# A change to a kernel

A Trainium2 kernel in raw Bass. Each change is traced through the code before it is run; then its result is given, and at the end why.

## The inputs

From the reference program:

~~~python
kernel_name = 'mk_perceiver_d2_seqx_r8_5c90c6'
~~~

The reference program's inputs, by name, type and shape:

~~~text
x: float32 [64, 32, 128]
ctx_1024: float32 [64, 257, 128]
mask_Bx1x1xS2_ff0: float32 [64, 1, 1, 257]
L0_xattn_Wq: float32 [128, 128]
L0_xattn_bq: float32 [128]
L0_xattn_Wk: float32 [128, 128]
L0_xattn_bk: float32 [128]
L0_xattn_Wv: float32 [128, 128]
L0_xattn_bv: float32 [128]
L0_xattn_Wo: float32 [128, 128]
L0_xattn_bo: float32 [128]
L0_attn_phazor: float32 [128, 2]
L0_attn_phazor_init: float32 [128, 2]
L0_attn_last_conv_re: float32 [128]
L0_attn_last_conv_im: float32 [128]
L0_ffn_Wg: float32 [128, 16]
L0_ffn_bg: float32 [16]
L0_ffn_W1: float32 [16, 128, 512]
L0_ffn_b1: float32 [16, 512]
L0_ffn_W2: float32 [16, 512, 128]
L0_ffn_b2: float32 [16, 128]
L1_xattn_Wq: float32 [3, 128, 128]
L1_xattn_bq: float32 [128]
L1_xattn_Wk: float32 [3, 128, 128]
L1_xattn_bk: float32 [128]
L1_xattn_Wv: float32 [3, 128, 128]
L1_xattn_bv: float32 [128]
L1_xattn_Wo: float32 [128, 128]
L1_xattn_bo: float32 [128]
L1_attn_wq: float32 [128, 128]
L1_attn_bq: float32 [128]
L1_attn_wk: float32 [128, 128]
L1_attn_bk: float32 [128]
L1_attn_wv: float32 [128, 128]
L1_attn_bv: float32 [128]
L1_attn_wo: float32 [128, 128]
L1_attn_bo: float32 [128]
L1_ffn_q_w: float32 [1024, 128]
L1_ffn_k_w: float32 [1024, 128]
L1_ffn_v_w: float32 [64, 128, 128]
L1_ffn_o_w: float32 [64, 128, 128]
L1_ffn_sel_v_w: float32 [64, 128]
L1_ffn_sel_o_w: float32 [64, 128]
L1_ffn_route_scale: float32 [1]
~~~

## The kernel

This version passes the check below. Parts that the changes do not touch are left out, as marked.

~~~python
from contextlib import ExitStack
import math
import numpy as np
import concourse.bass as bass
from concourse import mybir
ALU = mybir.AluOpType
ACT = mybir.ActivationFunctionType
F32 = mybir.dt.float32
BF16 = mybir.dt.bfloat16
U32 = mybir.dt.uint32
AX_X = mybir.AxisListType.X
B = 64
L = 32
D = 128
S = 257
NH = 16
DH = D // NH
PT = 128
TPB = PT // L
NT = B // TPB
TOK = B * L
# ... lines 22 to 28 left out
NE = 16
CAP = -(-TOK // NE)
HID = 512
HC = HID // PT
EB = 4
# ... lines 34 to 71 left out
def wait_count(eng, sem, count):
    if isinstance(count, int) and count <= 0:
        return
    eng.wait_ge(sem, count)
# ... lines 76 to 79 left out
def tile_steps(eng, step, first=2, tail=2, count=NT):
    for i in range(first):
        step(i)
    with eng.Fori(first, count) as i:
# ... lines 84 to 86 left out
def clear_counts(nc, sems):
    nums = sorted(s.num for s in sems)
    runs = []
    for n in nums:
        if runs and runs[-1].stop == n:
            runs[-1] = range(runs[-1].start, n + 1)
        else:
            runs.append(range(n, n + 1))
    with nc.Block() as block:
        @block.gpsimd
        def _(pool):
# ... lines 98 to 105 stand in the diff
        w = ctx.enter_context(nc.sbuf_tensor(f"moments_{tag}", [PT, 8, NT], F32))
        sems = []
# ... lines 108 to 129 stand in the diff
                dve.wait_ge(moment_done, 2)
                nc.vector.tensor_scalar(mean, msum, 0.5, None, ALU.mult).then_inc(moment_done, 1)
                nc.vector.scalar_tensor_tensor(var, dif, 0.25, dif, ALU.mult, ALU.mult).then_inc(moment_done, 1)
                dve.wait_ge(moment_done, 3)
                nc.vector.tensor_scalar(vsum, vsum, 1.0 / D, EPS, ALU.mult, ALU.add).then_inc(moment_done, 1)
                dve.wait_ge(moment_done, 6)
                nc.vector.tensor_tensor(var, var, vsum, ALU.add).then_inc(moment_done, 1)
# ... lines 137 to 147 stand in the diff
                    act.wait_ge(turned, k + 1)
                    nc.scalar.activation(xnT[:, 4 * G * k:4 * G * (k + 1), :],
                                         st.psum[:, k % 2, :].rearrange("p (b l) -> p b l", l=L),
# ... lines 151 to 184 stand in the diff
    with ExitStack() as ctx:
        sb = lambda n, shape, dt=F32: ctx.enter_context(nc.sbuf_tensor("a_" + n, shape, dt))
        sems = []
        def sem(n):
            sems.append(ctx.enter_context(nc.semaphore("a_" + n)))
            return sems[-1]
        ctx_in = sb("ctx_in", [PT, 4, SF, D])
# ... lines 192 to 213 left out
        wq, wk, wv, wo = (st.w[n] for n in ("L0_xattn_Wq", "L0_xattn_Wk", "L0_xattn_Wv", "L0_xattn_Wo"))
        bk, bvc = st.col["L0_xattn_bk"], st.col["L0_xattn_bv"]
# ... lines 216 to 218 left out
        with nc.Block() as block:
            @block.sync
            def _(sp):
                sp.dma_start(left_in[:], st.ctx[:, S - 1, :]).then_inc(lload, 16)
                sp.dma_start(bv_row[:], st.dram["L0_xattn_bv"].rearrange("(o d) -> o d", o=1)).then_inc(lload, 16)
                sp.wait_ge(lload, 32)
            @block.gpsimd
            def _(pool):
                for c in (0, S + 1):
                    nc.gpsimd.memset(ctxT[:, :, c:c + 1], 0.0)
                pool.wait_ge(st.weights_in, st.weights_count)
                for h in range(HG):
                    nc.gpsimd.tensor_scalar(womask[:, h, :], wo, cst["head4"][:, h:h + 1], None, ALU.mult)
            @block.tensor
            def _(pe):
# ... lines 234 to 239 left out
                for k in range(4):
                    mm = nc.tensor.matmul(psum[0:NH, k, :], cst["head16"], lprod[:, 16 * k:16 * (k + 1), :],
# ... lines 242 to 276 left out
            def _(act):
                act.wait_ge(lsm, 2)
                nc.scalar.activation(lprob[:], lprob[:], ACT.Exp).then_inc(lsm, 1)
# ... lines 280 to 288 left out
        T_BANK, KV_BANK, O_BANK, A_BANK = 4, 5, 6, 7
        V_AT = SF * PT
        KV, SC, PV, OUT = 1, 2, 4, 2
        with nc.Block() as block:
            @block.sync
            def _(sp):
                def step(i):
                    for j in range(TPB):
                        n = TPB * i + j
                        if live(i, j, 0):
                            wait_count(sp, turned, n - 3)
                            sp.dma_start(ctx_in[:, j, :, :], st.ctx[n, 0:SF * PT, :].rearrange(
                                "(t p) d -> p t d", p=PT)).then_inc(load_done[j], 16)
                tile_steps(sp, step, 1, 0)
# ... lines 303 to 333 left out
            def _(pe):
                def step(i):
                    for j in range(TPB):
                        n = TPB * i + j
                        if live(i, j, 0):
                            pe.wait_ge(load_done[j], 16 * (i + 1))
                            wait_count(pe, ctxT_kept, n)
                            for t in range(SF):
                                mm = nc.tensor.transpose(psum[:, T_BANK, PT * t:PT * (t + 1)], ctx_in[:, j, t, :],
                                                         st.ident)
                            mm.then_inc(turned, 1)
                        if live(i, j, SC):
# ... lines 346 to 349 left out
                            for t in range(SF):
                                mm = nc.tensor.matmul(psum[:, 2 * ((j - SC) % 2) + t, :],
# ... lines 352 to 354 left out
                        if live(i, j, KV):
# ... lines 356 to 361 left out
                            for t in range(SF):
# ... lines 363 to 365 left out
                                mm = nc.tensor.matmul(to, cst["ones"][0:1, :], bv_row[:], start=False, stop=True)
# ... lines 367 to 428 left out
            def _(act):
                nc.scalar.preload_act_table(ACT.Exp)
                def step(i):
                    for j in range(TPB):
# ... lines 433 to 445 left out
                        if live(i, j, KV):
# ... lines 447 to 453 left out
                            nc.scalar.activation(kT[:, (j - KV) % 2], psum[:, KV_BANK, 0:SF * PT], ACT.Identity,
                                                 bias=bk).then_inc(kT_kept, 1)
# ... lines 456 to 467 left out
class ContextProjection:
    BANKS = 4
    KEEP = 1
    def __init__(self, nc, st, tag, first, count, ctx, per=4):
        self.nc, self.st, self.first, self.count, self.per = nc, st, first, count, per
        sb = lambda n, shape: ctx.enter_context(nc.sbuf_tensor(f"p_{n}_{tag}", shape, F32))
        self.sems = []
        def sem(n):
            self.sems.append(ctx.enter_context(nc.semaphore(f"p_{n}_{tag}")))
            return self.sems[-1]
# ... lines 478 to 492 left out
    def project(self, pe, i, j):
        if self.is_live(i, j):
# ... lines 495 to 498 left out
            for t in range(SF):
                for tap in range(3):
                    mm = nc.tensor.matmul(st.psum[:, bank, D * t:D * (t + 1)],
# ... lines 502 to 505 left out
            for tap in range(3):
                mm = nc.tensor.matmul(st.psum[:, bank + 1, 0:S], st.convw[:, 1, tap, :], self.ctxT[:, c, tap:tap + S],
# ... lines 508 to 531 left out
def long_convolution(nc, st):
    x, psum = st.x, st.psum
    with ExitStack() as ctx:
        sb = lambda n, shape, dt=F32: ctx.enter_context(nc.sbuf_tensor("b_" + n, shape, dt))
        sems = []
        def sem(n):
            sems.append(ctx.enter_context(nc.semaphore("b_" + n)))
            return sems[-1]
# ... lines 540 to 548 left out
        ph_in, mag2_done, act_done, scale_done, power_done, tap_done, turned, x_done = map(sem, (
            "ph_in", "mag2_done", "act_done", "scale_done", "power_done", "tap_done", "turned", "x_done"))
        ahead = ContextProjection(nc, st, "b", CONV_AHEAD[0], CONV_AHEAD[1], ctx)
        with nc.Block() as block:
            @block.sync
            def _(sp):
                for k, n in enumerate(("phazor", "phazor_init")):
                    sp.dma_start(ph[:, 2 * k:2 * k + 2], st.dram["L0_attn_" + n]).then_inc(ph_in, 16)
                for k, n in enumerate(("last_conv_re", "last_conv_im")):
                    sp.dma_start(ph[:, 4 + k:5 + k], st.dram["L0_attn_" + n].rearrange("(p o) -> p o", o=1)
                                 ).then_inc(ph_in, 16)
                ahead.run(sp, ahead.load)
                ahead.finish(sp)
            @block.scalar
            def _(act):
                act.wait_ge(mag2_done, 4)
                nc.scalar.activation(w[:, 3:4], w[:, 2:3], ACT.Sqrt).then_inc(act_done, 1)
                act.wait_ge(act_done, 1)
                nc.scalar.activation(w[:, 4:5], w[:, 3:4], ACT.Exp, scale=-1.0).then_inc(act_done, 1)
                ahead.run(act, ahead.keep)
            @block.vector
            def _(dve):
# ... lines 571 to 607 left out
                nc.vector.scalar_tensor_tensor(y[:], st.xnT, filt[:, 0:1],
                                               past[:].unsqueeze(1).broadcast_to([PT, B, L]),
                                               ALU.mult, ALU.add).then_inc(tap_done, 1)
                for j in range(1, L):
                    dve.wait_ge(tap_done, j)
                    nc.vector.scalar_tensor_tensor(y[:, :, j:L], st.xnT[:, :, 0:L - j], filt[:, j:j + 1], y[:, :, j:L],
                                                   ALU.mult, ALU.add).then_inc(tap_done, 1)
                for k in range(4):
                    dve.wait_ge(turned, k + 1)
                    xk = x[:, 4 * k:4 * (k + 1), :].rearrange("p t d -> p (t d)")
                    nc.vector.tensor_tensor(xk, xk, psum[:, k, :], ALU.add)
            @block.tensor
            def _(pe):
                ahead.run(pe, ahead.project)
                pe.wait_ge(tap_done, L)
                for k in range(4):
                    for j in range(4):
                        t = 4 * k + j
                        mm = nc.tensor.transpose(psum[:, k, PT * j:PT * (j + 1)],
                                                 y[:, TPB * t:TPB * (t + 1), :].rearrange("p b l -> p (b l)"), st.ident)
                    mm.then_inc(turned, 1)
        clear_counts(nc, sems + ahead.sems)
def routed_ffn(nc, st):
    x, xn, psum, cst = st.x, st.xn, st.psum, st.cst
    with ExitStack() as ctx:
        sb = lambda n, shape, dt=F32: ctx.enter_context(nc.sbuf_tensor("c_" + n, shape, dt))
        sems = []
# ... lines 635 to 640 stand in the diff
        bg = sb("bg", [PT, NE])
        b1 = sb("b1", [NE * HC, PT])
        b1T = sb("b1T", [PT, NE * HC])
        logit = sb("logit", [PT, NT, NE])
        cand = sb("cand", [PT, NT, NE])
        onehot = sb("onehot", [PT, NT, NE])
        before = sb("before", [PT, 2, NT, NE])
        r = sb("r", [PT, 10, NT])
        dst = sb("dst", [PT, NT], U32)
        src = sb("src", [PT, NT], U32)
        back = sb("back", [PT, NT, D])
        w1 = sb("w1", [PT, EB, HID])
        w2 = sb("w2", [PT, EB, HC, D])
        b2 = sb("b2", [1, EB, D])
        rows = sb("rows", [PT, EB, D])
        rowsT = sb("rowsT", [PT, EB, CAP])
        hT = sb("hT", [PT, EB, HC, CAP])
# ... lines 658 to 666 stand in the diff
            def _(sp):
                sp.dma_start(wg[:], st.dram["L0_ffn_Wg"]).then_inc(route_in, 16)
                sp.dma_start(bg[:], st.dram["L0_ffn_bg"].rearrange("(o e) -> o e", o=1).broadcast_to([PT, NE])
                             ).then_inc(route_in, 16)
                sp.dma_start(b1[:], st.dram["L0_ffn_b1"].rearrange("e (c p) -> (e c) p", p=PT)).then_inc(route_in, 16)
                sp.wait_ge(zeroed, 1)
                sp.dma_start(slots[0:NE * CAP, :].rearrange("(p r) d -> p r d", p=PT), back[:]
                             ).then_inc(zero_stored, 16)
                ahead.run(sp, ahead.load)
                ahead.finish(sp)
                sp.wait_ge(zero_stored, 16)
            @block.tensor
            def _(pe):
                pe.wait_ge(route_in, 48)
                nc.tensor.transpose(psum[:, 2, 0:NE * HC], b1[:], cst["ident"][0:NE * HC, 0:NE * HC]
                                    ).then_inc(b1_turned, 1)
                for t in range(NT):
                    mm = nc.tensor.matmul(psum[:, 0, NE * t:NE * (t + 1)], st.xnT_flat[:, PT * t:PT * (t + 1)], wg[:],
                                          start=True, stop=True)
                mm.then_inc(logits_done, 1)
                pe.wait_ge(route, 10)
                nc.tensor.matmul(psum[:, 1, 0:NT * NE], cst["upto"], onehot[:], start=True, stop=False)
                nc.tensor.matmul(psum[:, 1, 0:NT * NE], cst["ones"], before[:, 0], start=False, stop=True
                                 ).then_inc(count_done, 1)
                ahead.run(pe, ahead.project)
            @block.scalar
            def _(act):
                act.wait_ge(route, 4)
                nc.scalar.activation(logit[:], logit[:], ACT.Exp).then_inc(exp_done, 1)
                act.wait_ge(b1_turned, 1)
                nc.scalar.activation(b1T[:], psum[:, 2, 0:NE * HC], ACT.Copy)
                ahead.run(act, ahead.keep)
            @block.vector
            def _(dve):
# ... lines 701 to 736 left out
                dve.wait_ge(count_done, 1)
                ps = psum[:, 1, 0:NT * NE].rearrange("p (t e) -> p t e", e=NE)
                counted(nc.vector.tensor_tensor(cand[:], ps, onehot[:], ALU.mult))
                dve.wait_ge(route, 11)
                counted(nc.vector.tensor_reduce(count, cand[:], AX_X, ALU.add))
                dve.wait_ge(route, 12)
                counted(nc.vector.tensor_scalar(keep, count, float(CAP), None, ALU.is_le))
                counted(nc.vector.tensor_scalar(slot, first, -float(CAP), float(NE * CAP - 1), ALU.mult, ALU.add))
                dve.wait_ge(route, 14)
                counted(nc.vector.tensor_tensor(slot, slot, count, ALU.add))
                counted(nc.vector.tensor_tensor(gk, gate, keep, ALU.mult))
                dve.wait_ge(route, 16)
                counted(nc.vector.tensor_tensor(dstf, slot, cst["token_row"], ALU.subtract))
                counted(nc.vector.tensor_tensor(srcf, slot, keep, ALU.mult))
                dve.wait_ge(route, 18)
                counted(nc.vector.tensor_tensor(dstf, dstf, keep, ALU.mult))
                nc.vector.tensor_copy(src[:], srcf)
                dve.wait_ge(route, 19)
                counted(nc.vector.tensor_tensor(dstf, dstf, cst["token_row"], ALU.add))
                dve.wait_ge(route, 20)
                nc.vector.tensor_copy(dst[:], dstf).then_inc(dst_done, 1)
            @block.gpsimd
            def _(pool):
                pool.wait_ge(dst_done, 1)
                pool.wait_ge(zero_stored, 16)
                for t in range(NT):
                    nc.gpsimd.indirect_dma_start(
                        out=slots, out_offset=bass.IndirectOffsetOnAxis(ap=dst[:, t:t + 1], axis=0),
                        in_=xn[:, t, :], in_offset=None).then_inc(scattered, 16)
                pool.wait_ge(scattered, 16 * NT)
        clear_counts(nc, ahead.sems)
# ... lines 768 to 776 stand in the diff
        with nc.Block() as block:
            @block.sync
            def _(sp):
                def step(i):
                    for j in range(EB):
                        e = EB * i + j
                        if is_live(i, j, 0):
                            wait_count(sp, y_done, e - EB + 1)
# ... lines 785 to 787 left out
                            sp.dma_start(b2[:, j, :], st.dram["L0_ffn_b2"][bass.ds(e, 1), :]).then_inc(w_in[j], 16)
# ... lines 789 to 793 left out
            def _(act):
                def step(i):
                    for j in range(EB):
                        e = EB * i + j
                        if is_live(i, j, 0):
                            wait_count(act, turned, e - EB + 1)
                            act.dma_start(rows[:, j, :], slots[bass.ds(e * CAP, CAP), :]).then_inc(row_in[j], 16)
                        if is_live(i, j, HL):
                            m, c = e - HL, (j - HL) % EB
                            act.wait_ge(h_done, m + 1)
                            wait_count(act, y_done, m - EB + 1)
                            for k in range(HC):
                                a = nc.scalar.activation(hT[:, c, k, :], psum[:, 1 + c % 2, CAP * k:CAP * (k + 1)],
                                                         ACT.Relu, bias=b1T[:, bass.ds(m * HC + k, 1)])
                            a.then_inc(hT_kept, 1)
# ... lines 809 to 812 left out
            def _(pe):
                def step(i):
                    for j in range(EB):
# ... lines 816 to 820 left out
                        if is_live(i, j, HL):
# ... lines 822 to 825 left out
                            for k in range(HC):
                                mm = nc.tensor.matmul(psum[:, 1 + c % 2, CAP * k:CAP * (k + 1)],
# ... lines 828 to 858 left out
            def _(pool):
                def step(i):
                    for j in range(EB):
                        if is_live(i, j, YL):
                            m, c = EB * i + j - YL, (j - YL) % EB
                            pool.wait_ge(y_kept, m + 1)
                            pool.dma_start(answers[bass.ds(m * CAP, CAP), :], y[:, c, :]).then_inc(y_stored[c], 16)
                steps(pool, step)
                for c in range(2):
                    pool.wait_ge(y_stored[c], 16 * NE // EB)
        clear_counts(nc, ahead.sems)
        ahead.first, ahead.count, ahead.per = *GATHER_AHEAD, 4
        with nc.Block() as block:
            @block.sync
            def _(sp):
                ahead.run(sp, ahead.load)
                ahead.finish(sp)
            @block.scalar
            def _(act):
                ahead.run(act, ahead.keep)
            @block.tensor
            def _(pe):
                ahead.run(pe, ahead.project)
            @block.gpsimd
            def _(pool):
                for t in range(NT):
                    nc.gpsimd.indirect_dma_start(
                        out=back[:, t, :], out_offset=None, in_=answers,
                        in_offset=bass.IndirectOffsetOnAxis(ap=src[:, t:t + 1], axis=0)).then_inc(gathered, 16)
                pool.wait_ge(gathered, 16 * NT)
# ... lines 889 to 902 stand in the diff
        def sem(n):
            sems.append(ctx.enter_context(nc.semaphore("d_" + n)))
            return sems[-1]
        mask_dram = nc.dram_tensor("mask_parts_dram", (B, 3, S), BF16).ap()
        vleft_dram = nc.dram_tensor("vleft_dram", (B, HG, D), F32).ap()
        wo = st.w["L1_xattn_Wo"]
        wv = [st.convw[:, 2, t, :] for t in range(3)]
# ... lines 910 to 917 left out
        pre_in, mask_step, mask_stored, last_turned, last_kept, vleft_done, vleft_kept, vleft_stored, ones_done = map(
            sem, ("pre_in", "mask_step", "mask_stored", "last_turned", "last_kept", "vleft_done", "vleft_kept",
                  "vleft_stored", "ones_done"))
        with nc.Block() as block:
            @block.sync
            def _(sp):
                sp.dma_start(last_in[:], st.ctx[:, S - 2:S, :]).then_inc(pre_in, 16)
                sp.dma_start(mask[:], st.dram["mask_Bx1x1xS2_ff0"].rearrange("b o u s -> (b o u) s")
                             ).then_inc(pre_in, 16)
                sp.wait_ge(mask_step, 6)
                sp.dma_start(mask_dram, parts[:]).then_inc(mask_stored, 16)
                sp.wait_ge(vleft_kept, 1)
                sp.dma_start(vleft_dram, vleft[:]).then_inc(vleft_stored, 16)
                sp.wait_ge(mask_stored, 16)
                sp.wait_ge(vleft_stored, 16)
            @block.gpsimd
            def _(pool):
                nc.gpsimd.memset(ones3[:], 1.0)
                for h in range(HG):
                    nc.gpsimd.tensor_scalar(womask[:, h, :], wo, cst["head4"][:, h:h + 1], None, ALU.mult)
            @block.tensor
            def _(pe):
                pe.wait_ge(pre_in, 32)
                for r in range(2):
                    mm = nc.tensor.transpose(psum[:, 0, B * r:B * (r + 1)], last_in[:, r, :], cst["ident"][0:B, 0:B])
                mm.then_inc(last_turned, 1)
                nc.tensor.matmul(psum[0:1, 2, 0:D], st.col["L1_xattn_bv"], wo, start=True, stop=True)
                pe.wait_ge(last_kept, 1)
                for r in range(2):
                    mm = nc.tensor.matmul(psum[0:B, 1, 0:D], lastT[:, r, :], wv[r], start=(r == 0), stop=(r == 1))
                mm.then_inc(vleft_done, 1)
# ... lines 949 to 978 left out
        scale = sb("scale", [PT, 2, PT])
# ... lines 980 to 984 left out
        s_done, ntop_done, exp_done, turned, pT_kept = (
            [sem(f"{n}{a}") for a in range(2)] for n in ("s_done", "ntop_done", "exp_done", "turned", "pT_kept"))
        T_BANK, A_BANK, O_BANK = 4, 6, 7
# ... lines 988 to 990 left out
        with nc.Block() as block:
            @block.sync
            def _(sp):
                def step(i):
                    for j in range(TPB):
                        n = TPB * i + j
                        if live(i, j, 0):
                            wait_count(sp, pv_done, n - 3)
                            sp.dma_start(v[:, j, :], st.v_dram[n]).then_inc(load_done[j], 16)
                            sp.dma_start(vl[:, j, :], vleft_dram[n]).then_inc(load_done[j], 16)
                            sp.dma_start(mp[:, j, :], mask_dram[n]).then_inc(load_done[j], 16)
                steps(sp, step)
# ... lines 1003 to 1021 left out
            def _(pe):
                def step(i):
                    for j in range(TPB):
                        n = TPB * i + j
                        if live(i, j, 0):
# ... lines 1027 to 1029 left out
                            for a in range(2):
                                wait_count(pe, exp_done[a], n)
                                for g in range(HALF * a, HALF * (a + 1)):
                                    nc.tensor.matmul(psum[:, g, 0:S], qbd[:, j % 2, HG * g:HG * (g + 1), :].rearrange(
                                        "p h l -> p (h l)"), keys, start=True, stop=False)
                                    mm = nc.tensor.matmul(psum[:, g, 0:S], ones3[:], mp[:, j, :],
# ... lines 1036 to 1068 left out
                        if live(i, j, TL):
                            m, c = n - TL, (j - TL) % 2
                            for a in range(2):
                                pe.wait_ge(exp_done[a], m + 1)
                                wait_count(pe, pT_kept[a], m)
                                for g in range(HALF):
                                    for t in range(SF):
                                        at = PT * (SF * g + t)
                                        mm = nc.tensor.transpose(psum[:, T_BANK + a, at:at + PT],
# ... lines 1078 to 1126 left out
            def _(act):
                nc.scalar.preload_act_table(ACT.Exp)
                def step(i):
                    for j in range(TPB):
                        n = TPB * i + j
                        if j % 2 == 0 and live(i, j, NORM):
# ... lines 1133 to 1137 left out
                            nc.scalar.activation(scale[:], both, ACT.Copy).then_inc(scale_kept, 1)
                        if live(i, j, 0):
                            wait_count(act, turned_l, n - 1)
                            wait_count(act, inv_done, n - 1)
                            for a in range(2):
                                act.wait_ge(ntop_done[a], n + 1)
                                for g in range(HALF * a, HALF * (a + 1)):
                                    ins = nc.scalar.activation(prob[:, j % 2, g, :], psum[:, g, 0:S], ACT.Exp,
                                                               bias=ntop[:, j % 2, g:g + 1],
                                                               accum_out=total[:, j % 2, g:g + 1])
                                ins.then_inc(exp_done[a], 1)
                        if live(i, j, TL):
                            m, c = n - TL, (j - TL) % 2
                            act.wait_ge(turned[0], m + 1)
# ... lines 1152 to 1158 left out
        clear_counts(nc, sems)
def rope_self_attention(nc, st):
    psum, cst, x = st.psum, st.cst, st.x
    q, rk = st.qT, st.xn_flat
    with ExitStack() as ctx:
        sb = lambda n, shape, dt=F32: ctx.enter_context(nc.sbuf_tensor("e_" + n, shape, dt))
        sems = []
        def sem(n):
            sems.append(ctx.enter_context(nc.semaphore("e_" + n)))
            return sems[-1]
        raw = sb("raw", [PT, 2, TOK])
# ... lines 1170 to 1177 stand in the diff
        sin_part = sb("sin_part", [PT, 2, 512])
        with nc.Block() as block:
            @block.tensor
            def _(pe):
                for k in range(8):
                    wait_count(pe, sin_done, k - 3)
                    nc.tensor.matmul(psum[:, k % 4, :], cst["rotate"], raw[:, k // 4, 512 * (k % 4):512 * (k % 4 + 1)],
                                     start=True, stop=True).then_inc(rotated, 1)
                nc.tensor.matmul(psum[0:1, 4, 0:D], st.col["L1_attn_bv"], wo, start=True, stop=True
                                 ).then_inc(bias_done, 1)
            @block.gpsimd
            def _(pool):
                for k, to in enumerate((q[:], rk)):
                    nc.gpsimd.tensor_tensor(by_batch(to), by_batch(raw[:, k]), over_b(cst["cos"], B), ALU.mult
                                            ).then_inc(cos_done, 1)
                for h in range(HG):
                    nc.gpsimd.tensor_scalar(womask[:, h, :], wo, cst["head4"][:, h:h + 1], None, ALU.mult)
            @block.vector
            def _(dve):
                for k in range(8):
# ... lines 1198 to 1203 left out
                    nc.vector.tensor_tensor(to, to, sin_part[:, k % 2], ALU.add)
                dve.wait_ge(bias_done, 1)
                nc.vector.tensor_tensor(out_bias[:], psum[0:1, 4, 0:D], st.row["L1_attn_bo"], ALU.add)
# ... lines 1207 to 1225 left out
        with nc.Block() as block:
            @block.gpsimd
            def _(pool):
                def step(i):
                    for j in range(2):
                        if is_live(i, j, 0):
                            n = 2 * i + j
                            wait_count(pool, s_done, n - 1)
                            for b in range(TPB):
                                ins = nc.gpsimd.tensor_tensor(
# ... lines 1236 to 1241 left out
            def _(pe):
                def step(i):
                    for j in range(2):
                        n = 2 * i + j
                        if is_live(i, j, 0):
# ... lines 1247 to 1253 left out
                            for b in range(TPB):
                                mm = nc.tensor.matmul(psum[32 * b:32 * (b + 1), j, :], qs[:, j, L * b:L * (b + 1)],
                                                      kbd[:, j, b], start=True, stop=True, tile_position=(0, 32 * b))
                            mm.then_inc(s_done, 1)
                        if is_live(i, j, PV):
# ... lines 1259 to 1263 left out
                            for g in range(HG):
                                for b in range(TPB):
                                    mm = nc.tensor.matmul(
# ... lines 1267 to 1337 left out
def switch_head_ffn(nc, st):
    psum, cst, x = st.psum, st.cst, st.x
    with ExitStack() as ctx:
        sb = lambda n, shape, dt=F32: ctx.enter_context(nc.sbuf_tensor("f_" + n, shape, dt))
        sems = []
        def sem(n):
            sems.append(ctx.enter_context(nc.semaphore("f_" + n)))
            return sems[-1]
# ... lines 1346 to 1369 left out
                def _(sp):
                    sp.dma_start(sel[:, 0:HE], st.dram["L1_ffn_sel_v_wT"]).then_inc(sel_in, 16)
                    sp.dma_start(sel[:, HE:2 * HE], st.dram["L1_ffn_sel_o_wT"]).then_inc(sel_in, 16)
                    sp.dma_start(rs[:], st.dram["L1_ffn_route_scale"].rearrange("(o n) -> o n", o=1)
                                 .broadcast_to([PT, 1])).then_inc(sel_in, 16)
                    sp.dma_start(qw[:], st.dram["L1_ffn_q_wT"]).then_inc(w_in, 16)
                    sp.dma_start(kw[:], st.dram["L1_ffn_k_wT"]).then_inc(w_in, 16)
                    sp.dma_start(vw[:], st.dram["L1_ffn_v_w"].rearrange("e d p -> d e p")).then_inc(w_in, 16)
                    sp.dma_start(ow[:], st.dram["L1_ffn_o_w"].rearrange("e p d -> p e d")).then_inc(w_in, 16)
                @block.tensor
                def _(pe):
                    pe.wait_ge(sel_in, 48)
                    for t in range(NT):
                        nc.tensor.matmul(psum[:, t // 4, PT * (t % 4):PT * (t % 4 + 1)],
                                         st.xnT_flat[:, PT * t:PT * (t + 1)], sel[:], start=True, stop=True
                                         ).then_inc(logits_done, 1)
                @block.scalar
                def _(act):
                    for k in range(4):
                        act.wait_ge(logits_done, 4 * (k + 1))
                        nc.scalar.activation(st.xn_flat[:, 512 * k:512 * (k + 1)], psum[:, k, :], ACT.Sigmoid
                                             ).then_inc(prob_done, 1)
# ... lines 1392 to 1441 left out
        S_BANK = (5, 7)
        SC, VL, CL = 1, 8, 11
# ... lines 1444 to 1447 left out
        with nc.Block() as block:
            @block.tensor
            def _(pe):
                def step(i):
                    for k in range(PER):
# ... lines 1453 to 1481 left out
                        if is_live(i, k, SC):
# ... lines 1483 to 1488 left out
                            for b in range(TPB):
                                mm = nc.tensor.matmul(psum[32 * b:32 * (b + 1), S_BANK[par], L * h:L * (h + 1)],
# ... lines 1491 to 1573 left out
            def _(dve):
                over_k = lambda a: a.unsqueeze(2).broadcast_to([PT, FH, L])
                def step(i):
                    for k in range(PER):
# ... lines 1578 to 1587 left out
                        if is_live(i, k, CL):
# ... lines 1589 to 1595 left out
                            for f in range(2):
                                dve.wait_ge(o_done, 2 * n + f + 1)
                                for e in range(4 * f, 4 * (f + 1)):
                                    part = psum[:, O_BANK + f, D * (e % 4):D * (e % 4 + 1)]
                                    g = gate_o[:, FE * h + e:FE * h + e + 1]
                                    if h == 0 and f == 0:
                                        wait_count(dve, pair_done, 3 * t)
                                        ins = nc.vector.tensor_scalar(acc[:, e], part, g, None, ALU.mult)
                                    else:
                                        dve.wait_ge(o_weighed, FE * n + e - 3)
                                        ins = nc.vector.scalar_tensor_tensor(acc[:, e % 4], part, g, acc[:, e % 4],
# ... lines 1607 to 1632 left out
        clear_counts(nc, sems)
WEIGHTS = ["L0_xattn_Wq", "L0_xattn_Wk", "L0_xattn_Wv", "L0_xattn_Wo", "L1_xattn_Wo",
           "L1_attn_wqT", "L1_attn_wkT", "L1_attn_wvT", "L1_attn_woT"]
COLUMNS = ["L0_xattn_bq", "L0_xattn_bk", "L0_xattn_bv", "L1_xattn_bq", "L1_xattn_bk", "L1_xattn_bv",
           "L1_attn_bq", "L1_attn_bk", "L1_attn_bv"]
ROWS = ["L0_xattn_bo", "L1_xattn_bo", "L1_attn_bo"]
def perceiver(nc, ins, out, stop_after=6):
    with ExitStack() as ctx:
        sb = lambda n, shape, dt=F32: ctx.enter_context(nc.sbuf_tensor(n, shape, dt))
        st = State()
        st.dram = ins
        st.ctx = ins["ctx_1024"]
        st.v_dram = nc.dram_tensor("v_dram", (B, PT, SF * D), F32).ap()
        st.x = sb("x", [PT, NT, D])
        st.xn = sb("xn", [PT, NT, D])
        st.xn_flat = st.xn[:].rearrange("p t d -> p (t d)")
        st.xnT_pad = sb("xnT", [PT, B, L + 2])
        st.xnT_flat = st.xnT_pad[:].rearrange("p b l -> p (b l)")[:, 0:TOK]
        st.qT = sb("qT", [PT, TOK])
        st.psum = ctx.enter_context(nc.psum_tensor("psum", [PT, 8, 512], F32))
        consts = sb("consts", [PT, CONST_COLS])
        st.cst = {n: consts[:, a:b] for n, (a, b) in CONST_AT.items()}
        st.ident = st.cst["ident"]
        wall = sb("wall", [PT, len(WEIGHTS), D])
        st.w = {n: wall[:, k, :] for k, n in enumerate(WEIGHTS)}
        cols = sb("cols", [PT, len(COLUMNS)])
        st.col = {n: cols[:, k:k + 1] for k, n in enumerate(COLUMNS)}
# ... lines 1660 to 1665 stand in the diff
        stored = ctx.enter_context(nc.semaphore("stored"))
        st.weights_count = 16 * (len(WEIGHTS) + len(COLUMNS) + len(ROWS) + 1 + 3)
        with nc.Block() as block:
            @block.sync
            def _(sp):
                sp.dma_start(st.x[:], ins["x"].rearrange("(t b) l d -> (b l) t d", b=TPB)).then_inc(x_in, 16)
                for k, n in enumerate(WEIGHTS):
                    sp.dma_start(wall[:, k, :], ins[n]).then_inc(st.weights_in, 16)
# ... lines 1674 to 1680 stand in the diff
                for k, n in enumerate(COLUMNS):
                    act.dma_start(cols[:, k:k + 1], ins[n].rearrange("(p o) -> p o", o=1)).then_inc(st.weights_in, 16)
                for k, n in enumerate(ROWS):
                    act.dma_start(rows[:, k, :], ins[n].rearrange("(o d) -> o d", o=1)).then_inc(st.weights_in, 16)
# ... lines 1685 to 1693 stand in the diff
                long_convolution(nc, st)
            if stop_after >= 3:
# ... lines 1696 to 1705 stand in the diff
            switch_head_ffn(nc, st)
        with nc.Block() as block:
            @block.sync
            def _(sp):
                sp.dma_start(out.rearrange("(t b) l d -> (b l) t d", b=TPB), st.x[:]).then_inc(stored, 16)
                sp.wait_ge(stored, 16)
_TURNED = {"L1_attn_wqT": "L1_attn_wq", "L1_attn_wkT": "L1_attn_wk", "L1_attn_wvT": "L1_attn_wv",
           "L1_attn_woT": "L1_attn_wo", "L1_ffn_q_wT": "L1_ffn_q_w", "L1_ffn_k_wT": "L1_ffn_k_w",
# ... lines 1714 to 1726 left out
def kernel(**inputs):
# ... lines 1728 to 1731 left out
    return _run(nc, [arrays], core_ids=[0]).results[0]["out_0"]
~~~

## The check

Each version is built for the chip and then run in the instruction-level simulator with its race detector on. The run must end, and the outputs must be finite and agree with the reference within bounds. A version can fail by a data race, a semaphore race, a deadlock, NaN or inf, wrong values, a read of memory that it has not written, or a refusal by the build. The simulator fills memory that was never written with NaN and refuses most reads of bytes that still belong to an earlier tile. The race detector takes semaphore waits and drains, with what follows from them, as order. Queue order serves between TensorE's matmuls and transposes, except in the row-tile case below; on another engine it does not order a compute instruction's write after an earlier compute instruction's read, whatever the distance. It also counts as data races, when nothing orders them, two engines on one PSUM bank and 32-partition quadrant, reads included; two matmuls from different row tiles of one tiling mode into one bank and quadrant; and two Pool instructions in which different Q7 cores both read or both write the same 16 partitions, the cores being counted from each operand's start partition. A wait on an engine's compute instruction covers its earlier compute instructions. Most reads of SBUF or PSUM bytes last written under another tensor's name are refused, padding included.

## Change 1, to the kernel above

~~~diff
--- before.py
+++ after.py
@@ -98,8 +98,8 @@
             for run in runs:
                 pool.sem_clear(run)
 class State:
-    pass
-def layer_norm(nc, st, tag, padded=False):
+    weights_pending = True
+def layer_norm(nc, st, tag, padded=False, products=()):
     st.xnT = st.xnT_pad[:, :, 1:L + 1] if padded else st.xnT_flat.rearrange("p (b l) -> p b l", l=L)
     with ExitStack() as ctx:
         stats = ctx.enter_context(nc.sbuf_tensor(f"stats_{tag}", [PT, NT, 6], F32))
@@ -108,22 +108,25 @@
         def sem(n):
             sems.append(ctx.enter_context(nc.semaphore(f"{n}_{tag}")))
             return sems[-1]
-        stats_done, moment_done, std_done, xn_done, turned, xnT_done = map(
-            sem, ("stats_done", "moment_done", "std_done", "xn_done", "turned", "xnT_done"))
+        stats_done, moment_done, std_done, xn_done, turned, xnT_done, made, kept, pad_done = map(
+            sem, ("stats_done", "moment_done", "std_done", "xn_done", "turned", "xnT_done", "made", "kept",
+                  "pad_done"))
         G = 4
         mean, var, std, rstd, dif, msum, vsum = (w[:, k, :] for k in range(7))
         x, xn, xnT = st.x, st.xn, st.xnT
+        results = [(k, p) for k in range(NT // G) for p in range(len(products))]
         with nc.Block() as block:
             @block.gpsimd
             def _(pool):
                 if padded:
-                    nc.gpsimd.memset(st.xnT_pad[:, :, 0:1], 0.0)
-                    nc.gpsimd.memset(st.xnT_pad[:, :, L + 1:L + 2], 0.0)
+                    nc.gpsimd.memset(st.xnT_pad[:, :, 0:1], 0.0).then_inc(pad_done, 1)
+                    nc.gpsimd.memset(st.xnT_pad[:, :, L + 1:L + 2], 0.0).then_inc(pad_done, 1)
             @block.vector
             def _(dve):
-                with dve.Fori(0, NT) as i:
-                    nc.vector.bn_stats(stats[:, i, :], x[:, i, :]).then_inc(stats_done, 1)
-                dve.wait_ge(stats_done, NT)
+                for t in range(NT):
+                    ins = nc.vector.bn_stats(stats[:, t, :], x[:, t, :])
+                ins.then_inc(stats_done, 1)
+                dve.wait_ge(stats_done, 1)
                 nc.vector.tensor_tensor(msum, stats[:, :, 1], stats[:, :, 4], ALU.add).then_inc(moment_done, 1)
                 nc.vector.tensor_tensor(dif, stats[:, :, 1], stats[:, :, 4], ALU.subtract).then_inc(moment_done, 1)
                 nc.vector.tensor_tensor(vsum, stats[:, :, 2], stats[:, :, 5], ALU.add).then_inc(moment_done, 1)
@@ -137,11 +140,17 @@
                 dve.wait_ge(std_done, 1)
                 nc.vector.reciprocal(rstd, std).then_inc(moment_done, 1)
                 dve.wait_ge(moment_done, 8)
-                with dve.Fori(0, NT) as i:
-                    nc.vector.tensor_scalar(xn[:, i, :], x[:, i, :], w[:, 0, bass.ds(i, 1)], w[:, 3, bass.ds(i, 1)],
+                for t in range(NT):
+                    nc.vector.tensor_scalar(xn[:, t, :], x[:, t, :], mean[:, t:t + 1], rstd[:, t:t + 1],
                                             ALU.subtract, ALU.mult).then_inc(xn_done, 1)
+                for n, (k, p) in enumerate(results):
+                    _, _, bias, scale, out = products[p]
+                    dve.wait_ge(made, n + 1)
+                    nc.vector.tensor_scalar(out[:, 512 * k:512 * (k + 1)], st.psum[:, 2 + n % 6, :], bias, scale,
+                                            ALU.add, ALU.mult).then_inc(kept, 1)
             @block.scalar
             def _(act):
+                nc.scalar.preload_act_table(ACT.Sqrt)
                 act.wait_ge(moment_done, 7)
                 nc.scalar.activation(std, var, ACT.Sqrt).then_inc(std_done, 1)
                 for k in range(NT // G):
@@ -151,34 +160,35 @@
                                          ACT.Copy).then_inc(xnT_done, 1)
             @block.tensor
             def _(pe):
-                for k in range(NT // G):
+                def turn(k):
                     pe.wait_ge(xn_done, G * (k + 1))
                     if k >= 2:
                         pe.wait_ge(xnT_done, k - 1)
                     for j in range(G):
                         mm = nc.tensor.transpose(st.psum[:, k % 2, PT * j:PT * (j + 1)], xn[:, G * k + j, :], st.ident)
                     mm.then_inc(turned, 1)
+                def multiply(n):
+                    k, p = results[n]
+                    taps, weights = products[p][0:2]
+                    pe.wait_ge(xnT_done, k + 1)
+                    wait_count(pe, kept, n - 5)
+                    for m, tap in enumerate(taps):
+                        src = st.xnT if tap is None else st.xnT_pad[:, :, tap:tap + L]
+                        mm = nc.tensor.matmul(st.psum[:, 2 + n % 6, :], weights[m], src[:, 16 * k:16 * (k + 1), :],
+                                              start=(m == 0), stop=(m == len(taps) - 1))
+                    mm.then_inc(made, 1)
+                if padded and products:
+                    pe.wait_ge(pad_done, 2)
+                if st.weights_pending:
+                    pe.wait_ge(st.weights_in, st.weights_count)
+                for k in range(NT // G + 1):
+                    if k < NT // G:
+                        turn(k)
+                    if k >= 1:
+                        for p in range(len(products)):
+                            multiply(len(products) * (k - 1) + p)
+        st.weights_pending = False
         clear_counts(nc, sems)
-def project_queries(nc, st, tag, taps, weights, bias, scale, out):
-    with ExitStack() as ctx:
-        q_done = ctx.enter_context(nc.semaphore(f"q_done_{tag}"))
-        q_kept = ctx.enter_context(nc.semaphore(f"q_kept_{tag}"))
-        with nc.Block() as block:
-            @block.tensor
-            def _(pe):
-                for k in range(4):
-                    for n, t in enumerate(taps):
-                        src = st.xnT if t is None else st.xnT_pad[:, :, t:t + L]
-                        mm = nc.tensor.matmul(st.psum[:, k, :], weights[n], src[:, 16 * k:16 * (k + 1), :],
-                                              start=(n == 0), stop=(n == len(taps) - 1))
-                    mm.then_inc(q_done, 1)
-            @block.vector
-            def _(dve):
-                for k in range(4):
-                    dve.wait_ge(q_done, k + 1)
-                    nc.vector.tensor_scalar(out[:, 512 * k:512 * (k + 1)], st.psum[:, k, :], bias, scale,
-                                            ALU.add, ALU.mult).then_inc(q_kept, 1)
-        clear_counts(nc, [q_done, q_kept])
 def cross_attention_over_queries(nc, st):
     psum, cst, x = st.psum, st.cst, st.x
     qT = st.qT
@@ -635,6 +645,7 @@
         def sem(n):
             sems.append(ctx.enter_context(nc.semaphore("c_" + n)))
             return sems[-1]
+        scattered, gathered, y_stored = st.scattered, st.gathered, st.y_stored
         slots = nc.dram_tensor("slots_dram", (NE * CAP + TOK, D), F32).ap()
         answers = nc.dram_tensor("answers_dram", (NE * CAP, D), F32).ap()
         wg = sb("wg", [PT, NE])
@@ -658,9 +669,9 @@
         y = sb("y", [PT, EB, D])
         top, total, gate, first, count, keep, slot, gk, dstf, srcf = (r[:, k, :] for k in range(10))
         over_e = lambda a: a.unsqueeze(2).broadcast_to([PT, NT, NE])
-        (route_in, zeroed, zero_stored, b1_turned, logits_done, route, exp_done, count_done, dst_done, scattered
-         , prefix_done) = map(sem, ("route_in", "zeroed", "zero_stored", "b1_turned", "logits_done", "route", "exp_done",
-                       "count_done", "dst_done", "scattered", "prefix_done"))
+        (route_in, zeroed, zero_stored, b1_turned, logits_done, route, exp_done, count_done, dst_done,
+         prefix_done) = map(sem, ("route_in", "zeroed", "zero_stored", "b1_turned", "logits_done", "route", "exp_done",
+                       "count_done", "dst_done", "prefix_done"))
         ahead = ContextProjection(nc, st, "c", ROUTE_AHEAD[0], ROUTE_AHEAD[1], ctx)
         with nc.Block() as block:
             @block.sync
@@ -768,9 +779,8 @@
         ahead.first, ahead.count, ahead.per = *EXPERT_AHEAD, 2 * EB
         row_in = [sem(f"row_in{k}") for k in range(EB)]
         w_in = [sem(f"w_in{k}") for k in range(EB)]
-        y_stored = [sem(f"y_stored{k}") for k in range(EB)]
-        turned, rowsT_kept, h_done, hT_kept, y_done, y_kept, gathered, x_done = map(sem, (
-            "turned", "rowsT_kept", "h_done", "hT_kept", "y_done", "y_kept", "gathered", "x_done"))
+        turned, rowsT_kept, h_done, hT_kept, y_done, y_kept, x_done = map(sem, (
+            "turned", "rowsT_kept", "h_done", "hT_kept", "y_done", "y_kept", "x_done"))
         HL, YL = 1, 2
         is_live = lambda i, j, lag: live(i, j, lag, NE, EB)
         steps = lambda eng, step: tile_steps(eng, step, 1, 1, NE // EB)
@@ -889,14 +899,12 @@
             @block.vector
             def _(dve):
                 dve.wait_ge(gathered, 16 * NT)
-                with dve.Fori(0, NT) as t:
-                    nc.vector.scalar_tensor_tensor(x[:, t, :], back[:, t, :], r[:, 7, bass.ds(t, 1)], x[:, t, :],
+                for t in range(NT):
+                    nc.vector.scalar_tensor_tensor(x[:, t, :], back[:, t, :], r[:, 7, t:t + 1], x[:, t, :],
                                                    ALU.mult, ALU.add)
         clear_counts(nc, sems + ahead.sems)
 def conv_cross_attention(nc, st):
     psum, cst, x, qT = st.psum, st.cst, st.x, st.qT
-    project_queries(nc, st, "q1", [0, 1, 2], [st.convw[:, 0, t, :] for t in range(3)], st.col["L1_xattn_bq"],
-                    DH ** -0.5, qT[:])
     with ExitStack() as ctx:
         sb = lambda n, shape, dt=F32: ctx.enter_context(nc.sbuf_tensor("d_" + n, shape, dt))
         sems = []
@@ -1170,8 +1178,8 @@
         womask = sb("womask", [PT, HG, D])
         out_bias = sb("out_bias", [1, D])
         wq, wk, wv, wo = (st.w["L1_attn_" + n] for n in ("wqT", "wkT", "wvT", "woT"))
-        project_queries(nc, st, "q2", [None], [wq], st.col["L1_attn_bq"], DH ** -0.5, raw[:, 0])
-        project_queries(nc, st, "k2", [None], [wk], st.col["L1_attn_bk"], 1.0, raw[:, 1])
+        layer_norm(nc, st, "n4", products=[([None], [wq], st.col["L1_attn_bq"], DH ** -0.5, raw[:, 0]),
+                                           ([None], [wk], st.col["L1_attn_bk"], 1.0, raw[:, 1])])
         by_batch = lambda a: a.rearrange("p (b l) -> p b l", l=L)
         over_b = lambda a, n: a.unsqueeze(1).broadcast_to([PT, n, L])
         rotated, sin_done, cos_done, bias_done = map(sem, ("rotated", "sin_done", "cos_done", "bias_done"))
@@ -1660,6 +1668,8 @@
         rows = sb("rows", [1, len(ROWS), D])
         st.row = {n: rows[:, k, :] for k, n in enumerate(ROWS)}
         st.convw = sb("convw", [PT, 3, 3, D])
+        st.scattered, st.gathered = (ctx.enter_context(nc.semaphore(n)) for n in ("scattered", "gathered"))
+        st.y_stored = [ctx.enter_context(nc.semaphore(f"y_stored{k}")) for k in range(EB)]
         st.weights_in = ctx.enter_context(nc.semaphore("weights_in"))
         x_in = ctx.enter_context(nc.semaphore("x_in"))
         pad_done = ctx.enter_context(nc.semaphore("pad_done"))
@@ -1674,7 +1684,6 @@
                 for k, n in enumerate(("L1_xattn_Wq", "L1_xattn_Wk", "L1_xattn_Wv")):
                     sp.dma_start(st.convw[:, k], ins[n].rearrange("t i o -> i t o")).then_inc(st.weights_in, 16)
                 sp.wait_ge(x_in, 16)
-                sp.wait_ge(st.weights_in, st.weights_count)
             @block.scalar
             def _(act):
                 act.dma_start(consts[:], ins["consts"]).then_inc(st.weights_in, 16)
@@ -1685,9 +1694,8 @@
         with ExitStack() as inner:
             st.ctx_all = inner.enter_context(nc.sbuf_tensor("ctx_all", [PT, B, S + 2], F32))
             if stop_after >= 1:
-                layer_norm(nc, st, "n0")
-                project_queries(nc, st, "q0", [None], [st.w["L0_xattn_Wq"]], st.col["L0_xattn_bq"], DH ** -0.5,
-                                st.qT[:])
+                layer_norm(nc, st, "n0", products=[([None], [st.w["L0_xattn_Wq"]], st.col["L0_xattn_bq"],
+                                                    DH ** -0.5, st.qT[:])])
                 cross_attention_over_queries(nc, st)
             if stop_after >= 2:
                 layer_norm(nc, st, "n1")
@@ -1696,10 +1704,11 @@
                 layer_norm(nc, st, "n2")
                 routed_ffn(nc, st)
             if stop_after >= 4:
-                layer_norm(nc, st, "n3", padded=True)
+                layer_norm(nc, st, "n3", padded=True, products=[
+                    ([0, 1, 2], [st.convw[:, 0, t, :] for t in range(3)], st.col["L1_xattn_bq"], DH ** -0.5,
+                     st.qT[:])])
                 conv_cross_attention(nc, st)
         if stop_after >= 5:
-            layer_norm(nc, st, "n4")
             rope_self_attention(nc, st)
         if stop_after >= 6:
             layer_norm(nc, st, "n5")
~~~

### Trace

1. The hunks in order.
- `State` gets `weights_pending = True`; `layer_norm` takes `products`.
- New semaphores `made`, `kept`, `pad_done`; `results` lists pairs (k, p).
- Pool memsets of the pad columns now increment `pad_done`; `bn_stats` is unrolled with one increment on the last.
- The normalising loop is unrolled; DVE then evacuates banks 2..7 into `out`.
- ACT preloads the Sqrt table.
- PE interleaves `turn` (banks 0, 1) with `multiply` (banks 2..7) and waits for `weights_in` once; `project_queries` goes.
- `scattered`, `gathered`, `y_stored` move from routed_ffn to `st`, outside the cleared list.
- The last routed_ffn loop is unrolled.
- The conv and rope phases lose their projections; n4 runs inside rope, n0 and n3 carry products.
- SP loses `sp.wait_ge(st.weights_in, st.weights_count)`.

2. `bn_stats`, t=0..15, writes `stats[:, t, :]`; only t=15 increments, and `dve.wait_ge(stats_done, 1)` follows. A wait on an instruction covers the engine's earlier ones, so rows 0..14 are ordered too. All 16x6 floats are written before columns 1, 2, 4 and 5 are read.

3. `moment_done`: msum, dif, vsum give 3; mean and var 5; scaled vsum 6; var sum 7; ACT waits 7; `reciprocal` gives 8. The waits are unchanged. `mean[:, t:t+1]` is `w[:, 0]` and `rstd` is `w[:, 3]`, since the unpack order is mean, var, std, rstd. These match the replaced indices. Both scalars are [128, 1] fp32, which the Trainium skill allows for VectorE.

4. PE order with 4 groups: turn(0), turn(1), multiply of group 0, turn(2), multiply 1, turn(3), multiply 2, multiply 3. turn(0) waits xn_done 4; turn(2) waits xnT_done 1, so ACT has finished reading bank 0; turn(3) waits xnT_done 2 for bank 1. multiply for group k waits xnT_done k+1. ACT's copy k waits only turned k+1, and turn(k) precedes every multiply that needs it. DVE performs all 16 normalisations before its first wait on `made`. No wait points back to a later instruction, so no cycle appears.

5. Can a projection bank be overwritten before DVE has read it? For one product, n=0..3 uses banks 2, 3, 4, 5 and never reuses one. For n4, n=0..7 uses 2, 3, 4, 5, 6, 7, 2, 3. n=6 waits kept 1, which is the evacuation of n=0; n=7 waits kept 2. DVE reaches kept 1 after made 1, long before n=6. The Trainium skill's PSUM page makes two engines on one bank and quadrant an error; here PE writes banks 0, 1 and a free projection bank, ACT reads only 0 and 1, and DVE reads a completed projection bank. The distance of six with `n - 5` is exact.

6. Accumulation: for taps [0, 1, 2], m=0 has start, m=2 stop, consecutive on PE in one bank. Transposes between groups go to banks 0 and 1, so the skill's rule that a first matmul clears written-bits over its whole bank cannot reach an open group. Each output is 512 fp32, one bank; the moving operand is 16 batches x 32 = 512 columns.

7. Padding in n3: tap 0 reads columns 0..31, tap 2 reads 2..33. ACT writes columns 1..32 of batches 16k..16k+15, exactly the batches that multiply k reads. Columns 0 and 33 come from the two memsets, each incrementing `pad_done`, and PE waits 2 before anything. The two memsets write different columns from the same start partition, so each Q7 core keeps its own partitions. ACT's columns are disjoint from both. The semaphore is `pad_done_n3`, distinct from the perceiver's own `pad_done`.

8. Who now guards the weights? The count is 16*(9+9+3+1+3)=400, from SP and ACT DMAs. In n0 the readers are transposes (`st.ident`), matmuls (`wq`) and DVE's bias column. PE waits for 400 before its first transpose, and DVE reads `bias` after `made`, which follows that wait. ACT and Pool read no weights in n0. x is still covered by `sp.wait_ge(x_in, 16)`. Phases after n0 stand behind block ends, as they did with SP's wait, and Pool in cross attention waits for the count itself. `weights_pending` turns false only after n0's block, so later norms skip the wait legitimately. `weights_in` is in no cleared list.

9. The removed projection blocks carried barriers. What needed them? Projections needed all of xnT; `xnT_done` k+1 now gives it per group. The consumers of `qT` and `raw` sit in later blocks, after layer_norm's own block and `clear_counts`. `qT` in n3 is written after the earlier attention's block has ended, and the printed routed_ffn lines never read it.

10. n4 inside rope: `raw` is allocated before, and products fill `raw[:, 0]` and `raw[:, 1]` for k=0..3, 512 columns each, all 2048. The next block's rotation reads it after that. `rk = st.xn_flat` is overwritten by Pool only in that next block, when the transposes of xn are finished. `ctx_all` has been released by then, so the few hundred bytes of `stats_n4` and `moments_n4` need no sum. `q` is not written by layer_norm here.

11. Semaphores on `st`: `scattered` reaches 256 over 16 scatters, `gathered` 256, each used in one phase, so a missing clear leaves no later wait to be satisfied early. `y_stored[c]` reaches 16*4=64 per slot and is used in one phase only. The printed final wait covers slots 0 and 1 alone; no printed wait names slots 2 and 3, and the change alters no increment or wait of theirs. Names carry no prefix now but collide with none printed.

12. The unrolled last loop uses `r[:, 7, t:t+1]` (gk), one tile per trip, disjoint rows of x; `gathered` 256 precedes it. The Sqrt preload comes before ACT's Sqrt, and Copy, by the Trainium skill, is filler in every set.

13. Weighing: no fault was found. The riskiest new access is the early read of constants and weights in n0 with SP's wait gone; `pe.wait_ge(st.weights_in, st.weights_count)` ahead of the first transpose closes it, and `made` carries it to DVE. The bank reuse in n4 is next, closed by `wait_count(pe, kept, n - 5)`. The forecast is a pass, with the residual risk in omitted lines.

Verdict before the run: it passes the check (chance of passing: 88 in 100).

### Result

The version passed the check.

## Why change 1 passed

A near version failed with a semaphore race:

~~~text
SemaphoreRace: Activation (I-3911) increments semaphore 233:xnT_done_n3 from 3 to 4 and is not ordered after PE (I-3929)'s wait for it >= 3, which can be met by Pool (I-3845) (incremented it to 1), Pool (I-3846) (incremented it to 2) and also by Pool (I-3845) (incremented it to 1) and this update: on hardware the wait may pass after either.
~~~

From that version to this one (the hunks that bear on the fault; 4 others are left out):

~~~diff
--- before.py
+++ after.py
@@ -109,6 +109,7 @@
             sems.append(ctx.enter_context(nc.semaphore(f"{n}_{tag}")))
             return sems[-1]
-        stats_done, moment_done, std_done, xn_done, turned, xnT_done, made, kept = map(
-            sem, ("stats_done", "moment_done", "std_done", "xn_done", "turned", "xnT_done", "made", "kept"))
+        stats_done, moment_done, std_done, xn_done, turned, xnT_done, made, kept, pad_done = map(
+            sem, ("stats_done", "moment_done", "std_done", "xn_done", "turned", "xnT_done", "made", "kept",
+                  "pad_done"))
         G = 4
         mean, var, std, rstd, dif, msum, vsum = (w[:, k, :] for k in range(7))
@@ -119,6 +120,6 @@
             def _(pool):
                 if padded:
-                    nc.gpsimd.memset(st.xnT_pad[:, :, 0:1], 0.0).then_inc(xnT_done, 1)
-                    nc.gpsimd.memset(st.xnT_pad[:, :, L + 1:L + 2], 0.0).then_inc(xnT_done, 1)
+                    nc.gpsimd.memset(st.xnT_pad[:, :, 0:1], 0.0).then_inc(pad_done, 1)
+                    nc.gpsimd.memset(st.xnT_pad[:, :, L + 1:L + 2], 0.0).then_inc(pad_done, 1)
             @block.vector
             def _(dve):
@@ -160,9 +161,8 @@
             @block.tensor
             def _(pe):
-                copied = 2 if padded else 0
                 def turn(k):
                     pe.wait_ge(xn_done, G * (k + 1))
                     if k >= 2:
-                        pe.wait_ge(xnT_done, copied + k - 1)
+                        pe.wait_ge(xnT_done, k - 1)
                     for j in range(G):
                         mm = nc.tensor.transpose(st.psum[:, k % 2, PT * j:PT * (j + 1)], xn[:, G * k + j, :], st.ident)
@@ -171,5 +171,5 @@
                     k, p = results[n]
                     taps, weights = products[p][0:2]
-                    pe.wait_ge(xnT_done, copied + k + 1)
+                    pe.wait_ge(xnT_done, k + 1)
                     wait_count(pe, kept, n - 5)
                     for m, tap in enumerate(taps):
@@ -178,4 +178,6 @@
                                               start=(m == 0), stop=(m == len(taps) - 1))
                     mm.then_inc(made, 1)
+                if padded and products:
+                    pe.wait_ge(pad_done, 2)
                 if st.weights_pending:
                     pe.wait_ge(st.weights_in, st.weights_count)
~~~

The place most easily broken is the padded norm n3, where two engines report to PE: Pool zeroes the pad columns and ACT copies xn transposed into the columns between. The passing version gives Pool its own semaphore, `.then_inc(pad_done, 1)`, and PE meets it with `pe.wait_ge(pad_done, 2)`. `xnT_done` then has one incrementing engine, ACT, so `pe.wait_ge(xnT_done, k + 1)` can only mean that copies 0 to k are done.

In the near version both memsets incremented `xnT_done`, and PE waited for `copied + k + 1` with `copied` 2. For k=0 that is 3. The message names two sets that can meet the wait for >= 3: one with both Pool increments, and one with the first Pool increment and ACT's update from 3 to 4. Two Pool increments make only 2, and ACT's updates come in order, so ACT's first copy must belong to both sets. The total 3 could thus be the first memset and two copies, with the second memset's column 33 still unwritten when tap 2 reads it. The rule: an increment that a wait did not count races with it when the wait can also be met with that increment in place of a counted one, and it is ordered neither after the wait nor after the increments that the wait counted.

Banks 2 to 7 stay safe through `wait_count(pe, kept, n - 5)`, and weights through the 400 wait ahead of the first transpose.

On a chip. No chip run of this version is shown, and a pass in the simulator leaves that open.

The trace in hindsight. Step 7 decided it: it names the separate `pad_done` and the wait for 2, though it does not say that sharing `xnT_done` would have raced. Steps 4, 5 and 8 close the cycle, bank and weight risks with correct numbers: kept 1 for n=6, kept 2 for n=7, and 400. Step 11 left slots 2 and 3 of `y_stored` without a printed wait; the result settles that doubt for the checker. Step 9 rested on printed lines of routed_ffn only for `qT`.

To carry over. When two engines report to one waiting engine, check that each has its own semaphore, or that every increment a wait does not count is ordered after that wait or after the increments it counts; a correct total does not show that, unless it counts every increment.
